# A change to a kernel

A Trainium2 kernel in raw Bass. Each change is traced through the code before it is run; then its result is given, and at the end why.

## The inputs

From the reference program:

~~~python
kernel_name = 'mk_gnn_resnorm_d2_gnn_r8_e627a1'
~~~

The reference program's inputs, by name, type and shape:

~~~text
x: float32 [6250, 64]
src: int32 [206250]
dst: int32 [206250]
edge_attr_64: float32 [206250, 64]
edge_type_4: int32 [206250]
L0_gnn_W1_w: float32 [64, 64]
L0_gnn_W1_b: float32 [64]
L0_gnn_W2_w: float32 [64, 64]
L0_gnn_W2_b: float32 [64]
L0_gnn_W_att_w: float32 [64, 64]
L0_gnn_W_att_b: float32 [64]
L0_gnn_a: float32 [128, 1]
L1_gnn_W_fc: float32 [64, 64]
L1_gnn_W_fcr: float32 [64, 64]
L1_gnn_loop_W: float32 [64, 64]
~~~

## The kernel

This version passes the check below. Parts that the changes do not touch are left out, as marked.

~~~python
import concourse.bass as bass
from concourse import mybir
from contextlib import ExitStack
P = 128
D = 64
N = 6250
E = 206250
TPC = 4
CH = TPC * P
NCH = -(-E // (2 * CH))
HT = NCH * TPC
HALF = HT * P
T = 2 * HT
SPC = 2 * TPC
NT = -(-N // P)
NPAD = NT * P
ACCW = NPAD + P
GT = 7
SHIFT = GT * P
NG = NT // GT
PAIRS = -(-GT // 2)
XW = D + 2
BIG = float(2.0 ** 100)
NW = 32
META = 12
STEP = 12
UNROLL = 8
HEAD = 2 * UNROLL
NZ = 8
BLK = -(-T // P)
AIDED = [k for k in range(2 * NZ - 1, NCH - 2, NZ)]
HW = P // 2
WIDE = 2 * UNROLL
SECOND = [k for k in range(WIDE, NCH - 2, WIDE)]
RPS = P // WIDE
def lagged(m, u, lag):
    d = u - lag
    return m * UNROLL + d, d % 4, m * (UNROLL // 4) + d // 4, d % 2, m * (UNROLL // 2) + d // 2
def ring(m, u, lag):
    d = u - lag
    return d % NZ, m * (UNROLL // NZ) + d // NZ
def pair(m, u, lag):
    d = u - lag
    return d // 2 % 4, m * (UNROLL // 8) + d // 8, d % 2 * CH
def live(m, k):
    return not isinstance(m, int) or 0 <= k < NCH
def late(m, count):
    return not isinstance(m, int) or count > 0
def run_steps(eng, lags, step, ahead=0, body=UNROLL):
    total = NCH + lags
    loops = (NCH - HEAD - ahead) // body
    per = body // UNROLL
    for s in range(HEAD):
        step(s // UNROLL, s % UNROLL)
    with eng.Fori(HEAD // UNROLL, HEAD // UNROLL + loops * per, per) as m:
        for b in range(per):
            for u in range(UNROLL):
                if per == 1:
                    step(m, u)
                else:
                    step(m + b, u, b)
    for s in range(HEAD + loops * body, total):
        step(s // UNROLL, s % UNROLL)
def edge_loads(m, k):
    if not isinstance(m, int):
        return 2
    left = min(max(E - HALF - k // 2 * 2 * CH, 0), 2 * CH)
    return 1 + (left >= P) + (left % P > 0)
def whole_slots(m, k):
    return [s for s in range(SPC) if s % 2 == 0 or not isinstance(m, int) or HALF + k * CH + s // 2 * P < E]
assert HEAD + (NCH - HEAD) // UNROLL * UNROLL <= (E - HALF) // CH
def aided(k):
    return k in AIDED
class Chain:
    def __init__(self, eng, sem, base=0):
        self.eng, self.sem, self.base, self.n = eng, sem, base, 0
    def __call__(self, ins):
        ins.then_inc(self.sem, 1)
        self.n += 1
        self.eng.wait_ge(self.sem, self.base + self.n)
def gnn_kernel(nc, x, src, dst, edge_attr, edge_type, W1, b1, W2, b2, Watt, batt, a, Wfc, Wfcr, loopW, out):
    f32, i32, u32, bf16 = mybir.dt.float32, mybir.dt.int32, mybir.dt.uint32, mybir.dt.bfloat16
    ALU, ACT, AX = mybir.AluOpType, mybir.ActivationFunctionType, mybir.AxisListType
    ds = bass.ds
    xtab = nc.dram_tensor("xtab", (NPAD, XW), f32).ap()
    htab = nc.dram_tensor("htab", (NPAD, D), f32).ap()
    negd = nc.dram_tensor("negd", (2 * HALF,), bf16).ap()
    sdd = nc.dram_tensor("sdd", (NPAD,), f32).ap()
    ctx = ExitStack()
    with ctx:
        def sb(name, shape, dt=f32):
            return ctx.enter_context(nc.sbuf_tensor(name, shape, dt))
        def sem(name):
            return ctx.enter_context(nc.semaphore(name))
# ... lines 95 to 110 left out
        iota = sb("iota", [P, P])
        iota_i = sb("iota_i", [P, P], i32)
        ones = sb("ones", [1, P])
        tiny = sb("tiny", [P, 1])
# ... lines 115 to 121 left out
        loopS = sb("loopS", [D, D])
        wl = sb("wl", [D, 8 * D + 1 + 2])
        wW1 = wl[:, 0:D]
        wW2, wWfc, wWfcr = (wl[:, i * D:(i + 2) * D] for i in (1, 3, 5))
        wAtt = wl[:, 7 * D:8 * D + 1]
        wa = wl[:, 8 * D + 1:8 * D + 3]
        bndM = sb("bndM", [P, 2])
        cont = sb("cont", [P, 1], bf16)
        join = sb("join", [P, 8])
        landed = sb("landed", [P, XW])
        src_row = sb("src_row", [1, P], i32)
        landed_act = sb("landed_act", [P, XW])
        src_act = sb("src_act", [1, HW], i32)
        zring = sb("zring", [P, NZ * SPC * XW])
        NF = 10560 - 4 * SPC * XW
        arena = sb("arena", [P, NF])
        at = [0]
        def carve(n, dt=f32):
            w = n if dt in (f32, i32, u32) else -(-n // 2)
            ap = arena[:, at[0]:at[0] + w]
            at[0] += w
            assert at[0] <= NF
            return ap if dt == f32 else ap.bitcast(dt)
        relb = sb("relb", [P, SPC])
        z = [zring[:, i * SPC * XW:(i + 1) * SPC * XW] for i in range(NZ)]
        z0 = [t.rearrange("p (s c) -> p s c", c=XW) for t in z]
        z1 = [t[:, 0:SPC * D].rearrange("p (s c) -> p s c", c=D) for t in z]
        neg = [sb(f"neg{i}", [P, 2 * CH + 1], bf16) for i in range(4)]
        M = [carve(CH) for _ in range(2)]
# ... lines 151 to 175 left out
        def carve1(n):
            ap = big[:, at1[0]:at1[0] + n]
            at1[0] += n
            assert at1[0] <= ACCW
            return ap
# ... lines 181 to 185 left out
        Y = carve1(CH)
        V = [carve1(SPC * P).rearrange("p (s c) -> p s c", c=P) for _ in range(2)]
# ... lines 188 to 198 left out
        XG = 25
# ... lines 200 to 205 left out
        ps = ctx.enter_context(nc.psum_tensor("ps", [P, 8 * 512], f32))
        def bank(i, a=0, b=512):
            return ps[:, i * 512 + a:i * 512 + b]
# ... lines 209 to 241 left out
        layers = []
        both_layers = (
            *(f"neg_loaded_{i}" for i in range(4)), *(f"z_loaded_{i}" for i in range(NZ)),
            "fwd_done", "max_done", "drop_ready", "bnd_done", "fac_product", "fac_ready",
            "onehot_ready", "sum_done", "acc_done", "aligned", "n_product", "sum_ready", "rows_done",
            "dve_epi", "centred", "squared", "var_ready", "std_ready", "join_product", "join_part", "join_done", "join_ready", "join_exp", "rows_low", "rows_high", "act_rows")
        own = (("xn_ready", "prodT", "prodTs", "w2_product", "x1_ready", "x1_kept", "x1T", "x1Ts", "h_product", "hl_product",
                "h_ready", "hl_ready", "h_stored", "layer_done"),
               ("den_out", "share_ready", "mean_ready", "root_ready", "last_rows"))
        for L in range(2):
            layers.append({n: sem(f"{n}{L}") for n in both_layers + own[L]})
            layers[L]["aided_so_far"] = L * len(AIDED)
            layers[L]["second_so_far"] = L * len(SECOND)
        s_rows_kept = sem("rows_kept")
        s_row_list = sem("row_list")
        s_act_kept = sem("act_rows_kept")
        s_act_list = sem("act_row_list")
        s_sdst_edge = sem("sdst_of_edges")
        s_score = sem("scores_ready")
        s_score_spread = sem("scores_spread")
        s_score_turned = sem("scores_turned")
        s_max_turned = sem("maxima_turned")
        s_exponent = sem("exponents_ready")
        s_exp = sem("exp_ready")
        s_score_part = sem("score_parts_done")
        s_edge_loaded = [sem(f"edge_loaded_{i}") for i in range(4)]
        s_edge_turned = sem("edges_turned")
        s_edge_out = sem("edges_turned_out")
        s_eh_turned = sem("eh_turned")
        s_eh_by_edge = sem("eh_by_edge")
        s_below_max = sem("below_maximum")
        s_exp_turned = sem("exp_turned")
        s_exp_by_edge = sem("exp_by_edge")
        s_exp_out = sem("exp_by_edge_out")
        s_sum_h_eh = sem("h_plus_eh")
        s_values = sem("values_ready")
        s_out = sem("out_stored")
        s_root = sem("root_plus_bias")
        NCONST = 22
        s_apart = sem("apart")
        def apart(eng):
            eng.sem_inc(s_apart, 1)
        block = ctx.enter_context(nc.Block())
        def v3(t):
            return t.rearrange("p (t c) -> p t c", c=D)
        def spread(t):
            return t.unsqueeze(2).to_broadcast([P, GT, D])
        def chunk_meta(eng, k, count):
            _, got = nc.values_load_multi_w_load_instructions(
                meta[0:1, ds(k * META, count)], engines=[eng.engine], min_val=0, max_val=N,
                skip_runtime_bounds_check_because="dst values, N for padding, or a difference of two")
            return got
        def step_meta(eng, m, u, lo, hi):
            _, got = nc.values_load_multi_w_load_instructions(
                by_step[0:1, ds((m * UNROLL + u) * STEP + lo, hi - lo)], engines=[eng.engine], min_val=0, max_val=N,
                skip_runtime_bounds_check_because="dst values, N for padding, or a difference of two")
            return got
        def table(t, k):
            return t[:, ds(k * SPC, SPC)]
        @block.sync
        def _(sp):
            def tiles_of(rows_, arr, done):
                whole = E // P // P * P
                nb, rest = whole // P, E // P - whole
                sp.dma_start(rows_[:, 0:nb, :], arr[0:whole * P].rearrange("(b q j) -> q b j", q=P, j=P)).then_inc(done, 16)
                sp.dma_start(rows_[0:rest, nb, :],
                             arr[whole * P:(whole + rest) * P].rearrange("(q j) -> q j", j=P)).then_inc(done, 16)
                sp.dma_start(rows_[rest:rest + 1, nb, 0:E % P],
                             arr[(whole + rest) * P:E].rearrange("(q j) -> q j", q=1)).then_inc(done, 16)
# ... lines 311 to 314 left out
            for lo, hi in ((0, full // 16 * 16), (full // 16 * 16, full)):
                sp.dma_start(xp[lo:hi, :, :], x[lo * NT:hi * NT, :].rearrange("(p t) c -> p t c", t=NT)).then_inc(s_xp, 16)
            sp.dma_start(xp[full:full + 1, 0:N - full * NT, :],
                         x[full * NT:N, :].rearrange("(p t) c -> p t c", p=1)).then_inc(s_xp, 16)
# ... lines 319 to 321 left out
            for i, lo in enumerate(range(0, NT, XG)):
                hi = min(lo + XG, NT)
                sp.wait_ge(s_xpart, 1 + i)
                sp.wait_ge(s_xtb, 1 + i)
                sp.dma_start(xtab.rearrange("(p t) c -> p t c", p=P)[:, lo:hi, :], xtb[:, lo:hi, :]).then_inc(s_xtd, 16)
            sp.wait_ge(s_const, 4)
            EP = T
            full = E // EP
            for lo, hi in ((0, full // 16 * 16), (full // 16 * 16, full)):
                sp.dma_start(drow[lo:hi, 1:EP + 1],
                             dst[lo * EP:hi * EP].rearrange("(p e) -> p e", e=EP)).then_inc(s_drow, 16)
            sp.dma_start(drow[full:full + 1, 1:E - full * EP + 1],
                         dst[full * EP:E].rearrange("(p e) -> p e", p=1)).then_inc(s_drow, 16)
            last = dst[0:(P - 1) * EP].rearrange("(p e) -> p e", e=EP)[:, EP - 1:EP]
            with nc.allow_non_contiguous_dma(reason="one element per partition"):
                sp.dma_start(drow[1:113, 0:1], last[0:112, :]).then_inc(s_drow, 16)
                sp.dma_start(drow[113:P, 0:1], last[112:P - 1, :]).then_inc(s_drow, 16)
# ... lines 339 to 341 left out
            sp.dma_start(sdd.rearrange("(p t) -> p t", p=P), sd_nodes[:, :]).then_inc(s_sdd, 16)
            sp.wait_ge(s_sdd, 16)
            sp.wait_ge(s_xpart, 2)
            sp.dma_start(sdst[:, 0:NPAD], sdd.rearrange("(o n) -> o n", o=1).to_broadcast([P, NPAD])).then_inc(s_sdl, 16)
            sp.wait_ge(s_negs, 1)
            sp.dma_start(negd.rearrange("(p e) -> p e", p=P), negs).then_inc(s_negd, 16)
            sp.wait_ge(s_negd, 16)
            sp.dma_start(cont[:, :], negd[HALF:HALF + 1].rearrange("(a b) -> a b", b=1).to_broadcast([P, 1])).then_inc(s_cont, 16)
            def list_rows(L, i):
                first = HALF + AIDED[0] * CH + 3 * P
                sp.dma_start(src_row[:, :],
                             src[ds(i * (NZ * CH) + first, P)].rearrange("(a e) -> a e", a=1)).then_inc(s_row_list, 16)
            def fetch_rows(L, tab, w, i):
                sp.wait_ge(s_row_list, (L["aided_so_far"] + i) * 16 + 16)
                for half, done in enumerate(("rows_low", "rows_high")):
                    if not isinstance(i, int):
                        sp.wait_ge(s_rows_kept, 2 * (L["aided_so_far"] + i) + half - 1)
                    apart(sp)
                    for lo in range(half * HW, (half + 1) * HW, 8):
                        _, at_ = nc.values_load_multi_w_load_instructions(
                            src_row[0:1, lo:lo + 8], engines=[sp.engine], min_val=0, max_val=N - 1,
                            skip_runtime_bounds_check_because="src holds node numbers")
                        for p in range(8):
                            sp.dma_start(landed[lo + p:lo + p + 1, 0:w], tab[ds(at_[p], 1), :]).then_inc(L[done], 16)
            def help_gather(L, tab, w):
                list_rows(L, 0)
                fetch_rows(L, tab, w, 0)
                with sp.Fori(1, len(AIDED)) as i:
                    list_rows(L, i)
                    fetch_rows(L, tab, w, i)
            sp.wait_ge(s_xtd, 32)
            help_gather(layers[0], xtab, XW)
            with sp.Fori(0, NG) as g:
                sp.wait_ge(layers[0]["h_ready"], g + 1)
                sp.dma_start(htab[ds(g * (GT * P), GT * P), :].rearrange("(t p) c -> p t c", p=P),
                             hs[:, ds(g * GT, GT), :]).then_inc(layers[0]["h_stored"], 16)
            sp.wait_ge(layers[0]["h_stored"], 16 * NG)
            help_gather(layers[1], htab, D)
            for g in range(NG):
                if g < NG - 1:
                    sp.wait_ge(layers[1]["rows_done"], g + 1)
                else:
                    sp.wait_ge(layers[1]["last_rows"], 1)
                full = min(GT, (N - g * GT * P) // P)
                sp.dma_start(out[g * GT * P:(g * GT + full) * P, :].rearrange("(t p) c -> p t c", p=P),
                             hs[:, g * GT:g * GT + full, :]).then_inc(s_out, 16)
# ... lines 388 to 391 left out
        def _(g):
# ... lines 393 to 401 left out
            g.iota(iota_i[:, :], pattern=[[1, P]], base=0, channel_multiplier=0).then_inc(s_const, 1)
            for t, value in ((ones[:, :], 1.0), (zring.rearrange("p (s c) -> p s c", c=XW)[:, :, D:D + 1], 1.0), (zero[:, :], 0.0), (tiny[:, :], 1e-30), (WRd[:, :], 0.0), (bndM[:, :], -BIG), (neg[0][:, 2 * CH:2 * CH + 1], 0.0),
                             (neg[1][:, 2 * CH:2 * CH + 1], 0.0), (neg[2][:, 2 * CH:2 * CH + 1], 0.0), (neg[3][:, 2 * CH:2 * CH + 1], 0.0), (W1b[:, :], 0.0), (xs[:, NT - 1, :], 0.0),
                             (W2d[:, :], 0.0), (WHd[:, :], 0.0), (WLd[:, :], 0.0)):
                g.memset(t, value).then_inc(s_const, 1)
            g.memset(xtb[:, :, D:D + 1], 1.0).then_inc(s_xones, 1)
            g.memset(by_step[:, :], 0).then_inc(s_const, 1)
            def gather(L, first, last, tab, zz, w, freed):
                for k in range(first, last):
                    if k >= NZ:
                        g.wait_ge(freed, k - NZ + 1)
                    for s in whole_slots(k // UNROLL, k)[:SPC - aided(k)]:
                        if k in SECOND and s == SPC - 2:
                            continue
                        rows_ = min(E - (HALF + k * CH + s // 2 * P), P) if s % 2 else P
                        g.indirect_dma_start(zz[k % NZ][0:rows_, s, 0:w], None, tab[:, :],
                                             bass.IndirectOffsetOnAxis(ap=srcT[0:rows_, k * SPC + s:k * SPC + s + 1], axis=0)
                                             ).then_inc(L[f"z_loaded_{k % NZ}"], 32 if k in SECOND and s == 0 else 16)
            g.wait_ge(s_srcT, 1)
            gather(layers[0], 0, NZ, x, z0, D, layers[0]["sum_done"])
            g.wait_ge(s_xtd, 32)
            gather(layers[0], NZ, NCH, xtab, z0, XW, layers[0]["sum_done"])
            L = layers[0]
            g.wait_ge(s_root, 1)
            for t in range(NG):
                if t >= 2:
                    g.wait_ge(L["centred"], t - 1)
                g.wait_ge(L["xn_ready"], t + 1)
                g.tensor_tensor(v3(summed[t % 2]), hs[:, t * GT:(t + 1) * GT, :], v3(share[t % 2]), ALU.add).then_inc(L["sum_ready"], 1)
            g.wait_ge(L["h_stored"], 16 * NG)
            gather(layers[1], 0, NCH, htab, z1, D, s_sum_h_eh)
            L = layers[1]
            for t in range(NG + 2):
# ... lines 435 to 448 left out
        def _(act):
# ... lines 450 to 459 left out
            for lo in range(0, NT, XG):
                hi = min(lo + XG, NT)
                act.activation(xtb[:, lo:hi, 0:D], xp[:, lo:hi, :], ACT.Copy).then_inc(s_xpart, 1)
            full = (NT - 1) * P
            act.dma_start(xs[:, 0:NT - 1, :], x[0:full, :].rearrange("(t p) c -> p t c", p=P)).then_inc(s_x, 16)
            act.dma_start(xs[0:N - full, NT - 1, :], x[full:N, :]).then_inc(s_x, 16)
            act.wait_ge(s_xtb, 2)
            act.activation(acc[:, :], zero[:, :].to_broadcast([P, ACCW + 2 * SHIFT]), ACT.Copy).then_inc(s_clear, 1)
            def exp_fac(L, m, u, lag):
                k, s4, n4, _, _ = lagged(m, u, lag)
                if live(m, k):
                    act.wait_ge(L["fac_product"], k + 1)
                    if late(m, n4):
                        act.wait_ge(L["acc_done"], (k - 3) * SPC)
                    act.activation(fac[:, 2 * s4:2 * s4 + 2], bank(7, 0, 2), ACT.Exp,
                                   scale=-1.0).then_inc(L["fac_ready"], 1)
            def load_flags(L, m, u, lag):
                k, _, _, _, _ = lagged(m, u, lag)
                p4, n8, off = pair(m, u, lag)
                if live(m, k) and not off:
                    if late(m, n8):
                        act.wait_ge(L["max_done"], k - 6)
                    for h in range(2):
                        part = negd[ds(h * HALF + k * CH, 2 * CH)].rearrange("(a e) -> a e", a=1)
                        act.dma_start(neg[p4][h * D:(h + 1) * D, 0:2 * CH], part.to_broadcast([D, 2 * CH])).then_inc(L[f"neg_loaded_{p4}"], 16)
            def load_edges(m, u, lag):
                load_flags(layers[1], m, u, lag)
                k, _, n4, _, _ = lagged(m, u, lag)
                if not live(m, k) or (u - lag) % 2:
                    return
                p2 = (u - lag) // 2 % 2
                if late(m, n4):
                    act.wait_ge(s_edge_turned, k - 2)
                by_half = ed_pair[p2].rearrange("p (i h c) -> p i h c", i=2 * TPC, h=2)
                for h in range(2):
                    left = E - HALF - k * CH if h and isinstance(m, int) else 2 * CH
                    whole, rest = min(max(left, 0), 2 * CH) // P, min(max(left, 0), 2 * CH) % P
                    if whole:
                        act.dma_start(by_half[:, 0:whole, h, :], edge_attr[ds(h * HALF + k * CH, whole * P), :].rearrange(
                            "(i p) c -> p i c", p=P)).then_inc(s_edge_loaded[p2], 16)
                    if rest:
                        act.dma_start(by_half[0:rest, whole, h, :], edge_attr[E - rest:E, :]).then_inc(s_edge_loaded[p2], 16)
            def keep_rows(L, m, u, zz, w, freed):
                for lag, half, done in ((-2, 0, "rows_low"), (1, 1, "rows_high")):
                    k, _, _, _, _ = lagged(m, u, lag)
                    if (u - lag) % NZ == NZ - 1 and (not isinstance(m, int) or aided(k)):
                        i = m - 1 if half == 0 else m - 2
                        act.wait_ge(L[done], (i + 1) * (16 * HW))
                        act.wait_ge(freed, k - NZ + 1)
                        act.activation(zz[NZ - 1][half * HW:(half + 1) * HW, SPC - 1, 0:w], landed[half * HW:(half + 1) * HW, 0:w],
                                       ACT.Copy).then_inc(s_rows_kept, 1)
            def list_act(k, half):
                act.dma_start(src_act[:, :], src[ds(k * CH + 3 * P + half * HW, HW)].rearrange("(a e) -> a e", a=1)).then_inc(s_act_list, 16)
            def keep_act(L, m, u, b, zz, w, freed):
                k = m * UNROLL + u
                if u == 0 and (b == 0 if not isinstance(m, int) else k in SECOND):
                    act.wait_ge(L["act_rows"], m * (8 * P))
                    act.wait_ge(freed, k - NZ + 1)
                    act.activation(zz[0][:, SPC - 2, 0:w], landed_act[:, 0:w], ACT.Copy).then_inc(s_act_kept, 2)
            def fetch_act(L, m, u, b, tab, w):
                b = m % 2 if isinstance(m, int) else b
                k = (m - b + 2) * UNROLL
                if isinstance(m, int) and k not in SECOND:
                    return
                if u == 0:
                    act.wait_ge(s_act_list, (2 * L["second_so_far"] + m) * 16 + 16)
                    if b == 0 and late(m, m):
                        act.wait_ge(s_act_kept, 2 * L["second_so_far"] + m)
                apart(act)
                _, at_ = nc.values_load_multi_w_load_instructions(
                    src_act[0:1, u * RPS:(u + 1) * RPS], engines=[act.engine], min_val=0, max_val=N - 1,
                    skip_runtime_bounds_check_because="src holds node numbers")
                for p in range(RPS):
                    row = b * HW + u * RPS + p
                    act.dma_start(landed_act[row:row + 1, 0:w], tab[ds(at_[p], 1), :]).then_inc(L["act_rows"], 16)
                if u == UNROLL - 1:
                    if b == 0:
                        list_act(k, 1)
                    elif not isinstance(m, int) or k + WIDE in SECOND:
                        list_act(k + WIDE, 0)
            def step0(m, u, b=0):
                L = layers[0]
                keep_rows(L, m, u, z0, XW, L["sum_done"])
                exp_fac(L, m, u, 4)
                k, _, _, s2, n2 = lagged(m, u, 4)
                if live(m, k):
                    act.wait_ge(s_exponent, k + 1)
                    if late(m, n2):
                        act.wait_ge(L["onehot_ready"], (k - 1) * SPC)
                    act.activation(pe_[:, s2 * SPC:(s2 + 1) * SPC], pd[:, s2 * SPC:(s2 + 1) * SPC], ACT.Exp).then_inc(s_exp, 1)
                k, s4, _, _, _ = lagged(m, u, 2)
                if live(m, k):
                    act.wait_ge(s_score, k + 1)
                    if late(m, k):
                        act.wait_ge(s_score_turned, k)
                    act.activation(eb.rearrange("p (s c) -> p s c", c=D),
                                   es[:, s4 * SPC:(s4 + 1) * SPC].unsqueeze(2).to_broadcast([P, SPC, D]),
                                   ACT.Copy).then_inc(s_score_spread, 1)
                load_flags(L, m, u, 0)
                keep_act(L, m, u, b, z0, XW, L["sum_done"])
                fetch_act(L, m, u, b, xtab, XW)
            act.wait_ge(s_tab, 1)
            act.wait_ge(s_xtd, 32)
            list_act(SECOND[0], 0)
            run_steps(act, 6, step0, ahead=WIDE, body=WIDE)
            def join_exp(L):
                act.wait_ge(L["join_ready"], 1)
                act.activation(join[:, 6:8], join[:, 4:6], ACT.Exp).then_inc(L["join_exp"], 1)
            def group_starts(L):
                apart(act)
                _, at_ = nc.values_load_multi_w_load_instructions(
                    group_at[0:1, 0:NG], engines=[act.engine], min_val=0, max_val=NPAD,
                    skip_runtime_bounds_check_because="first columns of node groups")
                act.wait_ge(L["join_done"], 1)
                return at_
            def align(L, at_, t, rows_):
                if t < NG:
                    if t >= 2:
                        act.wait_ge(L["n_product"], t - 1)
                    act.activation(merged[t % 2][0:rows_, :], acc[0:rows_, ds(at_[t], SHIFT)], ACT.Copy).then_inc(L["aligned"], 1)
            def square_and_root(L, t):
                act.wait_ge(L["centred"], t + 1)
                if t >= 2:
                    act.wait_ge(L["var_ready"], t - 1)
                act.activation(square[t % 2], ybuf[t % 2], ACT.Square).then_inc(L["squared"], 1)
                act.wait_ge(L["var_ready"], t + 1)
                act.activation(small[t % 2][:, 4 * GT:5 * GT], small[t % 2][:, 3 * GT:4 * GT], ACT.Sqrt).then_inc(L["std_ready"], 1)
            L = layers[0]
# ... lines 588 to 591 left out
            for t in range(NG + 2):
                q, r = t - 1, t - 2
                if t < NG:
                    act.wait_ge(L["prodT"], t + 1)
                    if t:
                        act.wait_ge(L["w2_product"], t)
                    act.activation(prodT[:, :], bank(2, 0, PAIRS * P), ACT.Copy).then_inc(L["prodTs"], 1)
                align(L, at_, t + 2, D + 1)
                if 0 <= q < NG:
                    square_and_root(L, q)
                if r >= 0:
                    act.wait_ge(L["h_product"], r + 1)
                    act.activation(hs[:, r * GT:(r + 1) * GT, :], v3(bank(6 + r % 2, 0, GT * D)), ACT.Copy).then_inc(L["h_ready"], 1)
                if 0 <= q < NG:
                    act.wait_ge(L["x1T"], q + 1)
                    act.activation(x1T[:, q * PAIRS * P:(q + 1) * PAIRS * P], bank(3, 0, PAIRS * P), ACT.Copy).then_inc(L["x1Ts"], 1)
                    act.activation(xs[:, q * GT:(q + 1) * GT, :], v3(x1b[q % 2])[:, 0:GT, :], ACT.Copy).then_inc(L["x1_kept"], 1)
            for q in range(NG):
                act.wait_ge(L["hl_product"], q + 1)
                act.activation(hl[:, q * GT:(q + 1) * GT, :], v3(bank(6 + (NG + q) % 2, 0, GT * D)), ACT.Copy).then_inc(L["hl_ready"], 1)
            act.wait_ge(L["aligned"], NG)
            act.activation(acc[:, :], zero[:, :].to_broadcast([P, ACCW + 2 * SHIFT]), ACT.Copy).then_inc(L["rows_done"], 1)
            def step1(m, u, b=0):
                L = layers[1]
# ... lines 616 to 618 left out
                if live(m, k):
                    act.wait_ge(s_exp_by_edge, k + 1)
                    if late(m, n2):
                        act.wait_ge(L["sum_done"], k - 1)
                    act.activation(V[s2][:, :, D:P], bank(4).rearrange("p (s c) -> p s c", c=D), ACT.Copy).then_inc(s_exp_out, 1)
                keep_act(L, m, u, b, z1, D, s_sum_h_eh)
                fetch_act(L, m, u, b, htab, D)
                k, _, _, s2, n2 = lagged(m, u, 0)
                if live(m, k):
                    act.wait_ge(s_edge_turned, k + 1)
                    if late(m, n2):
                        act.wait_ge(s_eh_by_edge, k - 1)
                    act.activation(edT[s2], bank(0), ACT.Copy).then_inc(s_edge_out, 1)
                k, _, _, s2, n2 = lagged(m, u, 2)
                if live(m, k):
                    act.wait_ge(s_below_max, k + 1)
                    if late(m, n2):
                        act.wait_ge(s_exp_by_edge, k - 1)
                    act.activation(Ex[s2], Xs, ACT.Exp).then_inc(s_exp_turned, 1)
                load_edges(m, u, -2)
            act.wait_ge(s_sdst_edge, NCH * SPC)
            act.wait_ge(layers[0]["h_stored"], 16 * NG)
            list_act(SECOND[0], 0)
            load_edges(0, 0, 0)
            load_edges(0, 1, 0)
            run_steps(act, 5, step1, ahead=WIDE, body=WIDE)
            L = layers[1]
            join_exp(L)
            at_ = group_starts(L)
            align(L, at_, 0, P)
            align(L, at_, 1, P)
            for t in range(NG + 2):
                if t < NG:
                    act.wait_ge(L["n_product"], t + 1)
                    if t >= 2:
                        act.wait_ge(L["share_ready"], t - 1)
                    nb = ps[:, t % 2 * 1024:t % 2 * 1024 + GT * P].rearrange("p (t c) -> p t c", c=P)
                    act.activation(v3(share[t % 2]), nb[:, :, D:P], ACT.Identity, bias=tiny[:, :]).then_inc(L["den_out"], 1)
                    align(L, at_, t + 2, P)
                if t >= 2:
                    square_and_root(L, t - 2)
        @block.tensor
        def _(pe):
            pe.wait_ge(s_const, NCONST)
            def rows_transposed(n):
                pe.wait_ge(s_rowf, n)
                for b in range(BLK):
                    q = min(P, T - b * P)
                    last = pe.transpose(ps[:, b * P:b * P + q], rowf[0:q, b, :], ident[0:q, 0:q])
                last.then_inc(s_rowT, 1)
# ... lines 669 to 687 left out
            def fac_products(L, m, u, lag):
                k, _, _, s2, n2 = lagged(m, u, lag)
                if live(m, k):
                    pe.wait_ge(L["drop_ready"], k + 1)
                    if late(m, k):
                        pe.wait_ge(L["fac_ready"], k)
                    for h in range(2):
                        last = pe.matmul(bank(7, h, h + 1), pick[:, h, :], drop[:, s2:s2 + 1], start=True, stop=True)
                    last.then_inc(L["fac_product"], 1)
            def join_products(L):
                pe.wait_ge(L["bnd_done"], NCH)
                pe.wait_ge(L["fac_ready"], NCH)
                pe.matmul(bank(7, 100, 101), pick[:, 0, :], M[(NCH - 1) % 2][:, CH - 1:CH], start=True, stop=True)
                pe.matmul(bank(7, 101, 102), pick[:, 1, :], bndM[:, (NCH - 1) % 2:(NCH - 1) % 2 + 1], start=True, stop=True).then_inc(L["join_product"], 1)
            def sums(L, m, u, lag, lhs, slots, rows_):
                k, _, _, s2, _ = lagged(m, u, lag)
                if isinstance(k, int) and k == NCH - 1:
                    join_products(L)
                if live(m, k):
# ... lines 707 to 712 left out
                    with pe.If(reach < NW):
                        for s in range(SPC):
                            last = pe.matmul(bank(5 + s % 2, 0, NW)[0:rows_, :], lhs[b][:, s, 0:rows_],
                                             oh[s2][:, s, 0:NW], start=s < 2, stop=s >= SPC - 2)
                        last.then_inc(L["sum_done"], 1)
                    with pe.Else():
                        for s in range(SPC):
                            last = pe.matmul(bank(5 + s % 2, s // 2 * P, (s // 2 + 1) * P)[0:rows_, :], lhs[b][:, s, 0:rows_],
                                             oh[s2][:, s, :], start=True, stop=True)
                        last.then_inc(L["sum_done"], 1)
            def step0(m, u):
                L = layers[0]
                sums(L, m, u, 5, z0, NZ, D + 1)
                k, _, _, s2, _ = lagged(m, u, 2)
                if live(m, k):
                    pe.wait_ge(s_score_spread, k + 1)
                    if late(m, k - 1):
                        pe.wait_ge(L["max_done"], k - 1)
                    for i in range(TPC):
                        last = pe.matmul(bank(s2, i * P, (i + 1) * P), eb[:, i * P:(i + 1) * P], ident[:, :], start=True, stop=True)
                    last.then_inc(s_score_turned, 1)
                k, _, _, s2, _ = lagged(m, u, 3)
                if live(m, k):
                    pe.wait_ge(L["max_done"], k + 1)
                    if late(m, k):
                        pe.wait_ge(s_exponent, k)
                    for i in range(TPC):
                        last = pe.matmul(bank(2, 2 * i, 2 * i + 2), M[s2][:, i * P:(i + 1) * P],
                                         ident[:, 0:P:D], start=True, stop=True)
                    last.then_inc(s_max_turned, 1)
                fac_products(L, m, u, 3)
            pe.wait_ge(s_tab, 1)
            run_steps(pe, 6, step0)
            L = layers[0]
            def n_products(t):
                pe.wait_ge(L["aligned"], t + 1)
                if t >= 2:
                    pe.wait_ge(L["xn_ready"], t - 1)
                for i in range(GT):
                    last = pe.matmul(bank(t % 2, i * (D + 1), (i + 1) * (D + 1)), merged[t % 2][0:D + 1, i * P:(i + 1) * P], W1b[:, :],
                                     start=True, stop=True)
                last.then_inc(L["n_product"], 1)
            def x1_products(q, use, weights, done):
                for i in range(PAIRS):
                    last = pe.matmul(bank(6 + use % 2, i * P, (i + 1) * P), x1T[:, (q * PAIRS + i) * P:(q * PAIRS + i + 1) * P],
                                     weights[:, :], start=True, stop=True)
                last.then_inc(L[done], 1)
# ... lines 760 to 797 left out
            def step1(m, u):
                L = layers[1]
# ... lines 800 to 814 left out
                if live(m, k):
                    pe.wait_ge(s_edge_loaded[s4 // 2], n4 * 32 + 16 * edge_loads(m, k))
                    if late(m, k):
                        pe.wait_ge(s_edge_out, k)
# ... lines 819 to 837 left out
            L = layers[1]
# ... lines 839 to 846 left out
        def _(dve):
# ... lines 848 to 854 left out
            def halves(t):
                return [t.rearrange("p (t h) -> p h t", h=2)[:, h, :] for h in range(2)]
# ... lines 857 to 921 left out
            dve.wait_ge(s_const, NCONST + 1)
            for lag, lo, width in ((1, 0, 3), (4, 3, 1), (6, 4, 3), (3, 7, 1), (5, 8, 3)):
                dve.tensor_copy(steps[:, lag:lag + NCH, lo:lo + width], metas[:, :, 0:width])
            plain, moved = (reach2[:, h, 0:NG] for h in range(2))
            chain(dve.tensor_scalar(plain, iota[0:1, 0:NG], float(SHIFT), None, ALU.mult))
# ... lines 927 to 930 left out
                last = dve.tensor_scalar(halves(biasT)[h], ps[:, h * HT:(h + 1) * HT], 0.0, 0.625, ALU.is_equal, ALU.mult)
            chain(last)
            dve.wait_ge(s_sdl, 16)
            dve.wait_ge(s_clear, 1)
            dve.wait_ge(s_negd, 16)
            dve.sem_inc(s_tab, 1)
            dve.wait_ge(s_cont, 16)
            dve.wait_ge(s_x, 32)
            dve.wait_ge(s_xtd, 32)
            dve.tensor_tensor(hs, xs[:, :, :], bank(3, 4 * D, 5 * D).unsqueeze(1).to_broadcast([P, NT, D]), ALU.add).then_inc(s_root, 1)
            def rows_landed(L, m, k, z8, n8):
                if z8 == 0 and late(m, n8 - 1):
                    dve.wait_ge(s_act_kept, 2 * L["second_so_far"] + n8 - 1)
                if z8 < NZ - 1:
                    dve.wait_ge(L[f"z_loaded_{z8}"], n8 * (16 * SPC) + 16 * len(whole_slots(m, k)))
                else:
                    dve.wait_ge(L[f"z_loaded_{z8}"], n8 * (16 * (SPC - 1)) + 16 * SPC)
                    if late(m, n8):
                        dve.wait_ge(s_rows_kept, 2 * (L["aided_so_far"] + n8))
            def scans(L, m, u, lag, scores, forward):
                k, s4, n4, s2, n2 = lagged(m, u, lag)
                p4, n8, off = pair(m, u, lag)
                dve.wait_ge(L[f"neg_loaded_{p4}"], (n8 + 1) * 32)
                prev = -BIG if isinstance(k, int) and k == 0 else M[1 - s2][:, CH - 1:CH]
                if late(m, k - 1):
                    dve.wait_ge(L["bnd_done"], k)
# ... lines 957 to 961 left out
                if late(m, n2):
                    dve.wait_ge(L["fac_product"], k - 1)
                if isinstance(k, int) and k == 0:
                    dve.memset(drop[:, 0:1], 0.0).then_inc(L["drop_ready"], 1)
                else:
                    dve.tensor_scalar(drop[:, s2:s2 + 1], M[s2][:, 0:1], prev, 0.0, ALU.subtract, ALU.max).then_inc(L["drop_ready"], 1)
                dve.scalar_tensor_tensor(bndM[:, s2:s2 + 1], M[s2][:, 0:1], bnd[:, ds(k, 1)], bndM[:, 1 - s2:2 - s2],
                                         ALU.add, ALU.max).then_inc(L["bnd_done"], 1)
            def join_factors(L):
# ... lines 971 to 981 left out
                dve.sem_inc(L["join_ready"], 1)
            def add_windows(L, m, u, lag, rows_, reach, first):
                k, s4, _, _, _ = lagged(m, u, lag)
                if not live(m, k):
                    return
                if isinstance(k, int) and k == NCH - 1:
                    join_factors(L)
                dve.wait_ge(L["sum_done"], k + 1)
                dve.wait_ge(L["fac_ready"], k + 1)
                apart(dve)
# ... lines 992 to 1014 left out
            def step0(m, u):
                L = layers[0]
# ... lines 1017 to 1020 left out
                if live(m, k):
# ... lines 1022 to 1026 left out
                    with dve.If(near < NW):
# ... lines 1028 to 1031 left out
                        for h in range(2):
                            dve.tensor_tensor(both[:, h, :, :], ohn[s4].rearrange("p (i h) w -> p h i w", h=2)[:, h, :, :],
                                              sdst[:, ds(first[h], NW)].unsqueeze(1).to_broadcast([P, TPC, NW]), ALU.mult).then_inc(s_sdst_edge, 1)
                        dve.wait_ge(s_sdst_edge, k * SPC + 3)
                        dve.tensor_reduce(mine, junk.rearrange("p (s w) -> p s w", w=NW), AX.X, ALU.add).then_inc(s_sdst_edge, SPC - 3)
# ... lines 1037 to 1048 left out
                if live(m, k):
# ... lines 1050 to 1056 left out
                    else:
                        dve.tensor_tensor(ts[:, sl], us[:, sl], z0[z8][:, :, D + 1], ALU.add).then_inc(s_score_part, 1)
                    dve.wait_ge(s_score_part, 2 * k + 1)
                    dve.tensor_tensor(ubb[:, sl], ts[:, sl], table(biasT, k), ALU.add).then_inc(s_score_part, 1)
# ... lines 1061 to 1078 left out
                if live(m, k):
                    dve.wait_ge(s_exp, k + 1)
                    if late(m, n2):
                        dve.wait_ge(L["sum_done"], k - 1)
                    apart(dve)
                    with dve.If(mid < NW):
# ... lines 1085 to 1091 left out
            def join_halves(L, rows_, chain):
                dve.wait_ge(L["join_exp"], 1)
                apart(dve)
                at_ = chunk_meta(dve, 0, 3)[2:]
                dve.wait_ge(L["acc_done"], NCH * SPC)
                for h in range(2):
                    one = acc[0:rows_, ds(at_[0] + h * SHIFT, 1)]
                    chain(dve.tensor_scalar(one, one, join[0:rows_, 6 + h:7 + h], None, ALU.mult))
                seam = acc[0:rows_, ds(at_[0], SHIFT)]
                dve.tensor_tensor(seam, seam, acc[0:rows_, ds(at_[0] + SHIFT, SHIFT)], ALU.add).then_inc(L["join_done"], 1)
            def mean(L, chain, t):
                sm = small[t % 2][:, GT:2 * GT]
                chain(dve.tensor_reduce(sm, v3(ybuf[t % 2]), AX.X, ALU.add))
                return dve.tensor_scalar(sm, sm, 1.0 / D, None, ALU.mult)
            def centre(L, chain, t):
                chain(mean(L, chain, t))
                y = v3(ybuf[t % 2])
                if L is layers[1]:
                    dve.wait_ge(L["centred"], t)
                dve.tensor_tensor(y, y, spread(small[t % 2][:, GT:2 * GT]), ALU.subtract).then_inc(L["centred"], 1)
            def variance(L, chain, t):
                sm = small[t % 2]
                dve.wait_ge(L["squared"], t + 1)
                chain(dve.tensor_reduce(sm[:, 2 * GT:3 * GT], v3(square[t % 2]), AX.X, ALU.add))
                dve.tensor_scalar(sm[:, 3 * GT:4 * GT], sm[:, 2 * GT:3 * GT], 1.0 / D, 1e-5, ALU.mult, ALU.add).then_inc(L["var_ready"], 1)
            def reciprocal_root(L, t):
                root = small[t % 2][:, 4 * GT:5 * GT]
                dve.wait_ge(L["std_ready"], t + 1)
                return dve.reciprocal(root, root)
            def scale(L, chain, t, dest):
                chain(reciprocal_root(L, t))
                return dve.tensor_tensor(dest, v3(ybuf[t % 2]), spread(small[t % 2][:, 4 * GT:5 * GT]), ALU.mult)
            L = layers[0]
# ... lines 1125 to 1166 left out
            def step1(m, u):
                L = layers[1]
# ... lines 1169 to 1180 left out
                if live(m, k):
                    if late(m, n2):
                        dve.wait_ge(L["sum_done"], k - 1)
                    apart(dve)
                    with dve.If(mid < NW):
# ... lines 1186 to 1202 left out
            L = layers[1]
# ... lines 1204 to 1230 left out
_INS = ['x', 'src', 'dst', 'edge_attr_64', 'edge_type_4', 'L0_gnn_W1_w', 'L0_gnn_W1_b', 'L0_gnn_W2_w', 'L0_gnn_W2_b',
        'L0_gnn_W_att_w', 'L0_gnn_W_att_b', 'L0_gnn_a', 'L1_gnn_W_fc', 'L1_gnn_W_fcr', 'L1_gnn_loop_W']
_OUTS = [((N, D), 'float32')]
def kernel(**inputs):
# ... lines 1235 to 1240 left out
    for name in _INS:
        a = _np.ascontiguousarray(inputs[name])
        arrays[f"in_{name}_dram"] = a
        args.append(nc.dram_tensor(f"in_{name}_dram", a.shape, _mybir.dt.from_np(a.dtype), kind="ExternalInput").ap())
    for i, (shape, dtype) in enumerate(_OUTS):
        dt = _mybir.dt.from_np(_np.dtype(dtype))
        args.append(nc.dram_tensor(f"out_{i}_dram", shape, dt, kind="ExternalOutput").ap())
# ... lines 1248 to 1252 left out
~~~

## The check

Each version is built for the chip and then run in the instruction-level simulator with its race detector on. The run must end, and the outputs must be finite and agree with the reference within bounds. A version can fail by a data race, a semaphore race, a deadlock, NaN or inf, wrong values, a read of memory that it has not written, or a refusal by the build. The simulator fills memory that was never written with NaN and refuses most reads of bytes that still belong to an earlier tile.

## Change 1, to the kernel above

~~~diff
--- before.py
+++ after.py
@@ -33,6 +33,9 @@
 WIDE = 2 * UNROLL
 SECOND = [k for k in range(WIDE, NCH - 2, WIDE)]
 RPS = P // WIDE
+EVERY = [k for k in range(WIDE, NCH - 2, UNROLL)]
+RPS0 = 13
+MORE = P - UNROLL * RPS0
 def lagged(m, u, lag):
     d = u - lag
     return m * UNROLL + d, d % 4, m * (UNROLL // 4) + d // 4, d % 2, m * (UNROLL // 2) + d // 2
@@ -131,7 +134,8 @@
         landed = sb("landed", [P, XW])
         src_row = sb("src_row", [1, P], i32)
         landed_act = sb("landed_act", [P, XW])
-        src_act = sb("src_act", [1, HW], i32)
+        src_act = sb("src_act", [1, UNROLL * RPS0], i32)
+        src_more = sb("src_more", [1, MORE], i32)
         zring = sb("zring", [P, NZ * SPC * XW])
         NF = 10560 - 4 * SPC * XW
         arena = sb("arena", [P, NF])
@@ -251,11 +255,13 @@
         for L in range(2):
             layers.append({n: sem(f"{n}{L}") for n in both_layers + own[L]})
             layers[L]["aided_so_far"] = L * len(AIDED)
-            layers[L]["second_so_far"] = L * len(SECOND)
+            layers[L]["kept_so_far"] = L * len(EVERY)
+            layers[L]["second"] = SECOND if L else EVERY
         s_rows_kept = sem("rows_kept")
         s_row_list = sem("row_list")
         s_act_kept = sem("act_rows_kept")
         s_act_list = sem("act_row_list")
+        s_more_rows = sem("more_rows")
         s_sdst_edge = sem("sdst_of_edges")
         s_score = sem("scores_ready")
         s_score_spread = sem("scores_spread")
@@ -264,7 +270,7 @@
         s_exponent = sem("exponents_ready")
         s_exp = sem("exp_ready")
         s_score_part = sem("score_parts_done")
-        s_edge_loaded = [sem(f"edge_loaded_{i}") for i in range(4)]
+        s_edge_loaded = [sem(f"edge_loaded_{i}") for i in range(2)]
         s_edge_turned = sem("edges_turned")
         s_edge_out = sem("edges_turned_out")
         s_eh_turned = sem("eh_turned")
@@ -351,10 +357,29 @@
                 first = HALF + AIDED[0] * CH + 3 * P
                 sp.dma_start(src_row[:, :],
                              src[ds(i * (NZ * CH) + first, P)].rearrange("(a e) -> a e", a=1)).then_inc(s_row_list, 16)
+            def fetch_more(i):
+                sp.wait_ge(s_row_list, i * 32 + 32)
+                if not isinstance(i, int):
+                    sp.wait_ge(s_act_kept, i)
+                apart(sp)
+                for lo in range(0, MORE, 8):
+                    _, at_ = nc.values_load_multi_w_load_instructions(
+                        src_more[0:1, lo:lo + 8], engines=[sp.engine], min_val=0, max_val=N - 1,
+                        skip_runtime_bounds_check_because="src holds node numbers")
+                    for p in range(8):
+                        row = UNROLL * RPS0 + lo + p
+                        sp.dma_start(landed_act[row:row + 1, 0:XW], xtab[ds(at_[p], 1), :]).then_inc(s_more_rows, 16)
+            def list_more(i):
+                first = EVERY[0] * CH + 3 * P + UNROLL * RPS0
+                sp.dma_start(src_more[:, :],
+                             src[ds(i * (UNROLL * CH) + first, MORE)].rearrange("(a e) -> a e", a=1)).then_inc(s_row_list, 16)
             def fetch_rows(L, tab, w, i):
-                sp.wait_ge(s_row_list, (L["aided_so_far"] + i) * 16 + 16)
+                lists = L["aided_so_far"] + len(EVERY) + i + 1
+                if L is layers[0] and not (isinstance(i, int) and i == len(EVERY)):
+                    lists = i * 2 + 2
+                sp.wait_ge(s_row_list, lists * 16)
                 for half, done in enumerate(("rows_low", "rows_high")):
-                    if not isinstance(i, int):
+                    if not isinstance(i, int) or i:
                         sp.wait_ge(s_rows_kept, 2 * (L["aided_so_far"] + i) + half - 1)
                     apart(sp)
                     for lo in range(half * HW, (half + 1) * HW, 8):
@@ -369,8 +394,17 @@
                 with sp.Fori(1, len(AIDED)) as i:
                     list_rows(L, i)
                     fetch_rows(L, tab, w, i)
+            def help_both(i):
+                list_rows(layers[0], i)
+                list_more(i)
+                fetch_rows(layers[0], xtab, XW, i)
+                fetch_more(i)
             sp.wait_ge(s_xtd, 32)
-            help_gather(layers[0], xtab, XW)
+            help_both(0)
+            with sp.Fori(1, len(EVERY)) as i:
+                help_both(i)
+            list_rows(layers[0], len(EVERY))
+            fetch_rows(layers[0], xtab, XW, len(EVERY))
             with sp.Fori(0, NG) as g:
                 sp.wait_ge(layers[0]["h_ready"], g + 1)
                 sp.dma_start(htab[ds(g * (GT * P), GT * P), :].rearrange("(t p) c -> p t c", p=P),
@@ -411,12 +445,12 @@
                     if k >= NZ:
                         g.wait_ge(freed, k - NZ + 1)
                     for s in whole_slots(k // UNROLL, k)[:SPC - aided(k)]:
-                        if k in SECOND and s == SPC - 2:
+                        if k in L["second"] and s == SPC - 2:
                             continue
                         rows_ = min(E - (HALF + k * CH + s // 2 * P), P) if s % 2 else P
                         g.indirect_dma_start(zz[k % NZ][0:rows_, s, 0:w], None, tab[:, :],
                                              bass.IndirectOffsetOnAxis(ap=srcT[0:rows_, k * SPC + s:k * SPC + s + 1], axis=0)
-                                             ).then_inc(L[f"z_loaded_{k % NZ}"], 32 if k in SECOND and s == 0 else 16)
+                                             ).then_inc(L[f"z_loaded_{k % NZ}"], 32 if k in L["second"] and s == 0 else 16)
             g.wait_ge(s_srcT, 1)
             gather(layers[0], 0, NZ, x, z0, D, layers[0]["sum_done"])
             g.wait_ge(s_xtd, 32)
@@ -509,7 +543,34 @@
                         act.activation(zz[NZ - 1][half * HW:(half + 1) * HW, SPC - 1, 0:w], landed[half * HW:(half + 1) * HW, 0:w],
                                        ACT.Copy).then_inc(s_rows_kept, 1)
             def list_act(k, half):
-                act.dma_start(src_act[:, :], src[ds(k * CH + 3 * P + half * HW, HW)].rearrange("(a e) -> a e", a=1)).then_inc(s_act_list, 16)
+                act.dma_start(src_act[:, 0:HW], src[ds(k * CH + 3 * P + half * HW, HW)].rearrange("(a e) -> a e", a=1)).then_inc(s_act_list, 16)
+            def list_act0(k):
+                act.dma_start(src_act[:, :], src[ds(k * CH + 3 * P, UNROLL * RPS0)].rearrange("(a e) -> a e", a=1)).then_inc(s_act_list, 16)
+            def keep_act0(m, u):
+                L = layers[0]
+                k = m * UNROLL + u
+                if u == 0 and (not isinstance(m, int) or k in EVERY):
+                    act.wait_ge(L["act_rows"], (m - 1) * (UNROLL * RPS0 * 16))
+                    act.wait_ge(s_more_rows, (m - 1) * (MORE * 16))
+                    act.wait_ge(L["sum_done"], k - NZ + 1)
+                    act.activation(z0[0][:, SPC - 2, :], landed_act[:, :], ACT.Copy).then_inc(s_act_kept, 1)
+            def fetch_act0(m, u):
+                k = (m + 1) * UNROLL
+                if isinstance(m, int) and k not in EVERY:
+                    return
+                if u == 0:
+                    act.wait_ge(s_act_list, m * 16)
+                    if late(m, m - 1):
+                        act.wait_ge(s_act_kept, m - 1)
+                apart(act)
+                _, at_ = nc.values_load_multi_w_load_instructions(
+                    src_act[0:1, u * RPS0:(u + 1) * RPS0], engines=[act.engine], min_val=0, max_val=N - 1,
+                    skip_runtime_bounds_check_because="src holds node numbers")
+                for p in range(RPS0):
+                    row = u * RPS0 + p
+                    act.dma_start(landed_act[row:row + 1, :], xtab[ds(at_[p], 1), :]).then_inc(layers[0]["act_rows"], 16)
+                if u == UNROLL - 1 and (not isinstance(m, int) or k + UNROLL in EVERY):
+                    list_act0(k + UNROLL)
             def keep_act(L, m, u, b, zz, w, freed):
                 k = m * UNROLL + u
                 if u == 0 and (b == 0 if not isinstance(m, int) else k in SECOND):
@@ -522,9 +583,9 @@
                 if isinstance(m, int) and k not in SECOND:
                     return
                 if u == 0:
-                    act.wait_ge(s_act_list, (2 * L["second_so_far"] + m) * 16 + 16)
+                    act.wait_ge(s_act_list, (L["kept_so_far"] + m) * 16 + 16)
                     if b == 0 and late(m, m):
-                        act.wait_ge(s_act_kept, 2 * L["second_so_far"] + m)
+                        act.wait_ge(s_act_kept, L["kept_so_far"] + m)
                 apart(act)
                 _, at_ = nc.values_load_multi_w_load_instructions(
                     src_act[0:1, u * RPS:(u + 1) * RPS], engines=[act.engine], min_val=0, max_val=N - 1,
@@ -537,7 +598,7 @@
                         list_act(k, 1)
                     elif not isinstance(m, int) or k + WIDE in SECOND:
                         list_act(k + WIDE, 0)
-            def step0(m, u, b=0):
+            def step0(m, u):
                 L = layers[0]
                 keep_rows(L, m, u, z0, XW, L["sum_done"])
                 exp_fac(L, m, u, 4)
@@ -556,12 +617,12 @@
                                    es[:, s4 * SPC:(s4 + 1) * SPC].unsqueeze(2).to_broadcast([P, SPC, D]),
                                    ACT.Copy).then_inc(s_score_spread, 1)
                 load_flags(L, m, u, 0)
-                keep_act(L, m, u, b, z0, XW, L["sum_done"])
-                fetch_act(L, m, u, b, xtab, XW)
+                keep_act0(m, u)
+                fetch_act0(m, u)
             act.wait_ge(s_tab, 1)
             act.wait_ge(s_xtd, 32)
-            list_act(SECOND[0], 0)
-            run_steps(act, 6, step0, ahead=WIDE, body=WIDE)
+            list_act0(EVERY[0])
+            run_steps(act, 6, step0, ahead=UNROLL)
             def join_exp(L):
                 act.wait_ge(L["join_ready"], 1)
                 act.activation(join[:, 6:8], join[:, 4:6], ACT.Exp).then_inc(L["join_exp"], 1)
@@ -940,7 +1001,10 @@
             dve.tensor_tensor(hs, xs[:, :, :], bank(3, 4 * D, 5 * D).unsqueeze(1).to_broadcast([P, NT, D]), ALU.add).then_inc(s_root, 1)
             def rows_landed(L, m, k, z8, n8):
                 if z8 == 0 and late(m, n8 - 1):
-                    dve.wait_ge(s_act_kept, 2 * L["second_so_far"] + n8 - 1)
+                    copies = n8 - 1
+                    if isinstance(m, int) and L is layers[0]:
+                        copies = min(copies, len(EVERY))
+                    dve.wait_ge(s_act_kept, L["kept_so_far"] + copies)
                 if z8 < NZ - 1:
                     dve.wait_ge(L[f"z_loaded_{z8}"], n8 * (16 * SPC) + 16 * len(whole_slots(m, k)))
                 else:
~~~

### Trace

1. The diff, hunk by hunk.
 - Constants `EVERY`, `RPS0 = 13`, `MORE`.
 - `src_act` grows to 104 int32, and `src_more` [1, MORE] is new.
 - `second_so_far` becomes `kept_so_far = L * len(EVERY)`; `L["second"]` is added; `s_more_rows` is new; `s_edge_loaded` shrinks from 4 semaphores to 2.
 - Sync queue: `fetch_more`, `list_more` and `help_both`; new `s_row_list` counts; the layer-0 call is replaced by a loop plus a tail.
 - Gather: `SECOND` becomes `L["second"]`.
 - Scalar queue: `list_act` writes `src_act[:, 0:HW]`; `list_act0`, `keep_act0` and `fetch_act0` are new; `fetch_act` counts use `kept_so_far`; layer-0 `run_steps` uses `ahead=UNROLL` and the default body.
 - Vector: `rows_landed` counts copies by `kept_so_far` and `copies`.

2. Numbers. `NCH` = ceil(206250/1024) = 202, CH = 512. `AIDED` is 15, 23, ..., 199, 24 entries. `SECOND` is 16, 32, ..., 192, 12 entries. `EVERY` is 16, 24, ..., 192, 23 entries. `UNROLL * RPS0` = 104, `MORE` = 24, together 128 rows.

3. Two `s_edge_loaded` semaphores: is any index above 1 used? `load_edges` uses `p2 = (u - lag) // 2 % 2`, and the PE wait uses `s4 // 2` with s4 in 0..3. Both stay in 0..1. Space grows by 40 + 24 words per partition at most, which is small.

4. `s_row_list` on the sync queue. Each `help_both(i)` adds 32, and both fetches wait for `32*i + 32`, the sum of everything issued so far, so sharing one semaphore between two list DMAs is harmless. After 23 trips the sum is 46 lists. The tail `list_rows(layers[0], 23)` makes 47, and its wait is 0 + 23 + 23 + 1 = 47. Layer 1 with i = 0 waits for 24 + 23 + 0 + 1 = 48, the 48th list. These agree.

5. Overwriting `landed`. For i = 23 as a Python int, the new `or i` keeps the `s_rows_kept` wait at 45 and 46, which are the copies of trip 22. Overwriting `landed_act[104:128]` in `fetch_more(i)` waits for `s_act_kept >= i`, so copy i-1 is done. Both are covered.

6. Can sync and scalar deadlock? `fetch_more(i)` waits for the copy in `keep_act0` at m = i+1, u = 0. That copy needs `s_more_rows` at `i * 384`, filled by trips 0..i-1, and `act_rows` at `i * 1664`, filled by the scalar queue's own fetches at m = 1..i. The high copy at m = i+1, u = 0 needs `rows_high` from trip i-1, already fetched. The low copy at u = 5 needs trip i, half 0, which waits only for copy 2i-1 of the previous group. No cycle appears.

7. `keep_act0` counts. Chunk 16 falls at m = 2: `act_rows` 1664 = 104 * 16, `s_more_rows` 384 = 24 * 16. The last, chunk 192 at m = 24, needs 23 * 1664 = 38272 from fetches at m = 1..23. The source, `z0[0]` slot 6, is skipped by the gather through `L["second"]`, and slot 0's increment of 32 keeps `z_loaded_0` whole. `list_act0(k)` reads `src` from `k*CH + 3*P`, and `list_more` continues at +104, so row numbers match.

8. Vector waits. Chunk 16 has n8 = 2, copies = 1. Chunk 200 has n8 = 25, copies = min(24, 23) = 23. Layer 1 starts at 23 and adds two per pair of bodies. `s_act_kept` therefore agrees across the layers.

9. Does `s_act_list` agree too? Layer 0 issues `list_act0(EVERY[0])` first: 1 list. `run_steps(act, 6, step0, ahead=UNROLL)`: loops = (202 - 16 - 8) // 8 = 22, so the hardware loop runs m = 2..23.
 - m = 0: k = 8, not in `EVERY`, returns.
 - m = 1: k = 16, waits for 16, and at u = 7 lists 24, making 2.
 - m = 2..23 in the loop: m is not an int, so `not isinstance(m, int) or k + UNROLL in EVERY` is always true. That is 22 lists, for chunks 32 to 200.
 - m = 23: k = 192, waits for 23 * 16 = 368, and at u = 7 issues `list_act0(200)`, the 24th list, though 200 is not in `EVERY`.
 - m = 24 and 25: k = 200 and 208, both return.
 The sum is 24 lists, 384, and the 24th is never waited for.

10. Layer 1 then issues `list_act(SECOND[0], 0)`, the 25th, which lands at 400. `fetch_act` with m = 0, u = 0 waits for `(L["kept_so_far"] + m) * 16 + 16` = (23 + 0) * 16 + 16 = 384. That value needs only 24 lists' worth of increments, so the spare list satisfies it. The old code had 12 pairs, with 2 * 12 = 24 lists, and waited for 25 * 16 = 400. The new base of 23 counts copies, not lists.

11. Consequence in layer 1. After the wait, the scalar queue loads `src_act[0:1, 0:8]` into registers while the 25th DMA into `src_act[:, 0:64]` may be in flight. Does another wait cover it? The lines between are `load_edges` and the step's other waits, on other semaphores; none names `s_act_list`. The left-out top of `step1` handles other chunks at this point. The Trainium skill's DMA page says only the full completion count shows the data has landed, and that issue on one queue does not order it.

12. Two writes as well: the 24th list writes `src_act[:, :]` and the 25th writes `src_act[:, 0:64]`, with no wait on the 24th between them. The same page says two DMAs through one engine are not ordered. At m = 1 the wait is 400 where the 26th list (416) is wanted, so the shortfall of one list repeats through layer 1.

13. Other effects of the same shortfall: the wait for 384 can also be met by mixed increments of lists 24 and 25, a semaphore race, and stale row numbers would give wrong values. The unordered access to `src_act`, the register load against the 25th list, exists on every schedule, and the overlapping write comes before the wait. Layer 0's new counts close. The forecast is a data race on `src_act` at the start of layer 1.

Verdict before the run: it fails with a data race (chance of passing: 6 in 100).

### Result

The version failed with a semaphore race.

~~~text
SemaphoreRace: Activation (I-17198) waits for semaphore $230 act_row_list >= 384, which can be met by Activation (I-16876) (incremented it to 384) and also by Activation (I-17192) (incremented it to 400): on hardware the wait may pass after either.
~~~

## Trying a fix

Steps 9 and 10 found it: I-16876 is likely the spare `list_act0(200)` reaching 384, I-17192 layer 1's list reaching 400. The repair tried here drops the spare. So m = 23 belongs outside the hardware loop.

~~~diff
--- before.py
+++ after.py
@@ -623,5 +623,5 @@
             act.wait_ge(s_xtd, 32)
             list_act0(EVERY[0])
-            run_steps(act, 6, step0, ahead=UNROLL)
+            run_steps(act, 6, step0, ahead=WIDE)
             def join_exp(L):
                 act.wait_ge(L["join_ready"], 1)
~~~

With `ahead=WIDE` there are 21 loop trips, m = 2..22, the last listing chunk 192. At m = 23 the integer test sees 200 outside `EVERY` and lists nothing. Layer 0 issues 23 lists, so 384 is exactly layer 1's first list, and its later waits align. Chunk 192 is still fetched and kept in the unrolled tail. The risk is a fault later in layer 1 that the early stop hid; the printed counts there close. Chance of passing: 88 in 100.

The patched version passed the check.

The run confirms the repair: one list per entry of `EVERY`, so the 384 wait counts layer 1's first list and no spare write of `src_act` is left. The patched version was not run on a chip. It cures the fault without an added wait; one loop body moves into the unrolled tail. `fetch_act` still counts lists by `kept_so_far`, a number of copies that agrees only while the two totals stay equal.

## Why change 1 failed

The deciding rule is in the message, and the Trainium skill's DMA page supports it: only the full count shows landed data, and two DMAs in flight on one semaphore can fill each other's count. Before the change, layer 0 used `ahead=WIDE`, so its hardware loop's last list was for a chunk in `SECOND`. A chip would be harmed: the wait can pass before layer 1's list lands, leaving stale row numbers in `src_act`.

The trace in hindsight. The cause was reached in steps 9 to 11; the last step then ranked wrongly. Step 13 names "a semaphore race" among the "other effects" and forecasts a data race because "the overlapping write comes before the wait". It assumed, without checking, that the checker reports the overlap of the two list DMAs first. The overlapping write of step 12 is I-17192, which was issued before the wait of I-17198, and the run reported no data race on it; in the patched version the spare list is not issued, so that overlap is gone.

Step 13's "Layer 0's new counts close" holds for the waits within layer 0, but not for the lists issued there on `s_act_list`: step 9 counted 24, and layer 0 waits for only 23 of them.

Step 7 is wrong to call `z0[0]` slot 6 the source: in `keep_act0` it is the destination of the copy, and `landed_act` is the source. Its conclusion that the gather skips that slot still holds.

To carry over. When one semaphore serves two phases and one phase changes its number of DMAs, count the increments actually issued, a hardware loop's unconditional last trip included; a wait one short is itself a semaphore race where the increment that it leaves out is ordered neither after the wait nor after the increments that it counts, and here that is what the checker reported.
